# A change to a kernel

A Trainium2 kernel in raw Bass. Each change is traced through the code before it is run; then its result is given, and at the end why.

## The inputs

From the reference program:

~~~python
kernel_name = 'mk_gnn_ffn_d1_gnn_r8_116ae7'
~~~

The reference program's inputs, by name, type and shape:

~~~text
x: float32 [6250, 256]
src: int32 [100000]
dst: int32 [100000]
edge_attr_3: float32 [100000, 3]
L0_gnn_W: float32 [256, 256]
L0_gnn_a_src: float32 [8, 32]
L0_gnn_a_dst: float32 [8, 32]
L0_gnn_edge_W: float32 [256, 3]
L0_gnn_edge_b: float32 [256]
L0_gnn_bias: float32 [256]
L0_ffn_Wr: float32 [256, 8]
L0_ffn_br: float32 [8]
L0_ffn_ln_g: float32 [8, 256]
L0_ffn_ln_b: float32 [8, 256]
L0_ffn_W1: float32 [8, 256, 1024]
L0_ffn_b1: float32 [8, 1024]
L0_ffn_W2: float32 [8, 1024, 256]
L0_ffn_b2: float32 [8, 256]
~~~

## The kernel

This version passes the check below. Parts that the changes do not touch are left out, as marked.

~~~python
from contextlib import ExitStack
import concourse.bass as bass
from concourse import mybir
F32 = mybir.dt.float32
I32 = mybir.dt.int32
ALU = mybir.AluOpType
ACT = mybir.ActivationFunctionType
AX = mybir.AxisListType
ds = bass.ds
P = 128
N, IN, H, D, EF, E = 6250, 256, 8, 32, 3, 100000
X, HID, TOPK = 8, 1024, 2
HD = H * D
KH = IN // P
HW = H * (D + 1)
HS = HD + H
J = -(-N // P)
# ... lines 18 to 20 left out
U = 2
UE = U * P
CS = 8
CT = CS * U
SLOTS = -(-(-(-E // UE) + J - 1) // CS) * CS
PAIRS = SLOTS - J + 1
T = PAIRS * U
NCH = SLOTS // CS
EP = T * P
R = 8
SG = -(-SLOTS // P)
TS = SLOTS * U
# ... lines 33 to 38 stand in the diff
XS_TILES = MOE_TILES + 2
AHEAD = 3
LIST_TILES = MOE_TILES + AHEAD + 1
LN_EPS = 1e-5
BIG = 1.5e38
assert GROUPS * GT == J and SLOTS % CS == 0 and RING % 2 == 0
H_AT = 0
W1_AT = 0
W1_WORDS = KH * X * HID
W2_AT = W1_AT + W1_WORDS
W2_WORDS = HID // P * X * IN
ACC_AT = W2_AT + W2_WORDS
# ... lines 51 to 53 left out
REST_AT = ACC_AT + ACC_WORDS
# ... lines 55 to 63 left out
def semaphores(nc, ctx, *names):
    return [ctx.enter_context(nc.semaphore(n)) for n in names]
def merge_stats(nc, dve, st, mv, turn, merged, var_made):
    nc.vector.tensor_tensor(mv[:, 0, :], st[:, :, 1], st[:, :, 4], ALU.add).then_inc(merged, 1)
    nc.vector.tensor_tensor(mv[:, 1, :], st[:, :, 1], st[:, :, 4], ALU.subtract).then_inc(merged, 1)
    nc.vector.tensor_tensor(mv[:, 2, :], st[:, :, 2], st[:, :, 5], ALU.add).then_inc(merged, 1)
    dve.wait_ge(merged, turn * 4 + 2)
    nc.vector.tensor_tensor(mv[:, 1, :], mv[:, 1, :], mv[:, 1, :], ALU.mult).then_inc(merged, 1)
    nc.vector.tensor_scalar(mv[:, 4, :], mv[:, 0, :], 0.5, None, ALU.mult)
    dve.wait_ge(merged, turn * 4 + 4)
    nc.vector.scalar_tensor_tensor(mv[:, 3, :], mv[:, 1, :], IN / 4.0, mv[:, 2, :], ALU.mult, ALU.add).then_inc(var_made, 1)
def prepare(nc, c, d):
    with ExitStack() as ctx:
# ... lines 77 to 87 stand in the diff
            def __init__(self, start, end):
                self.at, self.end = start, end
            def take(self, n, rows=slice(0, P)):
                self.at += n
                assert self.at <= self.end
                return c.arena[rows, self.at - n:self.at]
        work, lists = Region(H_AT + J * HS, ACC_AT), Region(ACC_AT, REST_AT)
        row = slice(0, 1)
        h_all = c.h_all
# ... lines 97 to 100 left out
        zeros = work.take(UE)
        below = work.take(PAIRS)
        slot_id, t_col, t_col_i, j_col, j_col_i = (work.take(SG) for _ in range(5))
        st = work.take(GT * 6).rearrange("p (k s) -> p k s", k=GT)
        mv = work.take(5 * GT).rearrange("p (s k) -> p s k", k=GT)
        sd, rs = work.take(GT), work.take(GT)
        xn = work.take(GT * IN).rearrange("p (k i) -> p k i", k=GT)
        xT = work.take(3 * IN).rearrange("p (b i) -> p b i", b=3)
        hi_row, hi_tile, iota_t, val_row = (work.take(PAIRS, row) for _ in range(4))
        p_int, p_by32, p_by8 = (work.take(1) for _ in range(3))
# ... lines 111 to 117 stand in the diff
        eps = c.eps
        pairs = dict(k=U)
        dst_pairs, src_pairs, ea_pairs = (table.rearrange("(s k) e -> s (k e)", **pairs) for table in (d.dst_rows, d.src_rows, d.ea_rows))
        ps = c.psum
        XT, HB, VAL, WA = 0, 3, 6, 7
        WA_COL = (PAIRS // 2)
        bank = lambda k: 2 if k == GT - 1 else k % 2
        block = ctx.enter_context(nc.Block())
        @block.gpsimd
        def _(pool):
# ... lines 128 to 133 left out
            pool.iota(slot_id, [[P, SG]], base=0, channel_multiplier=1, **ia).then_inc(consts_made, 1)
            pool.iota(p_int.bitcast(I32), [[0, 1]], base=0, channel_multiplier=1).then_inc(consts_made, 1)
            pool.iota(bo_row.rearrange("p (x r h) -> p x r h", x=2, h=H), [[-4, 2], [0, 4], [1, H]], base=0, channel_multiplier=0, **ia).then_inc(consts_made, 1)
            pool.iota(low_row.rearrange("p (t h) -> p t h", h=H), [[0, CT], [1, H]], base=0, channel_multiplier=0, **ia).then_inc(consts_made, 1)
            pool.wait_ge(t_made, 2)
            for g in range(SG):
# ... lines 140 to 144 left out
        def _(sp):
            with nc.allow_non_contiguous_dma(reason="last target of each edge pair"):
                sp.dma_start(hi_row.bitcast(I32), dst_pairs.rearrange("s e -> e s")[UE - 1:UE, :]).then_inc(hi_loaded, 16)
# ... lines 148 to 167 left out
            sp.dma_start(d.rel[1:1 + SG * P, :].rearrange("(g p) e -> p g e", p=P), rel).then_inc(rel_stored, 16)
            sp.wait_ge(tiles_gathered, 16 * 3 * SG)
            for g in range(SG):
                of = ea_rows[:, g, :].rearrange("p (k f e) -> p k f e", k=U, f=EF + 1)
                to = d.ea_slots[:, g * P:(g + 1) * P, :].rearrange("f p (k e) -> p k f e", k=U)
                for k in range(U):
                    sp.dma_start(to[:, k], of[:, k]).then_inc(lists_stored, 16)
            sp.wait_ge(rel_stored, 16)
            sp.wait_ge(zeros_stored, 64)
# ... lines 177 to 184 stand in the diff
        def _(act):
            act.sem_inc(h_copied, 2)
            act.dma_start(w_nat, d.W.rearrange("(k p) i -> p k i", p=P)).then_inc(w_loaded, 16)
# ... lines 188 to 196 stand in the diff
            act.dma_start(c.ln_g[:, :, :], d.ln_gT.rearrange("(k p) e -> p k e", p=P)).then_inc(small_loaded, 16)
            act.dma_start(c.ln_b[:, :, :], d.ln_bT.rearrange("(k p) e -> p k e", p=P)).then_inc(small_loaded, 16)
            def deviation(i):
                act.wait_ge(var_made, i + 1)
                nc.scalar.activation(sd, mv[:, 3, :], ACT.Sqrt, bias=eps[:, :], scale=1.0 / IN).then_inc(sd_made, 1)
            def take_xT(i, k):
                act.wait_ge(xT_made, i * GT + (k + 1))
                act.wait_ge(h_made, i * GT + (k + 1))
                nc.scalar.copy(xT[:, bank(k), :], ps[:, XT + bank(k), 0:IN]).then_inc(xT_copied, 1)
# ... lines 206 to 222 left out
        def _(pe):
# ... lines 224 to 261 left out
            for n, (rows, made) in enumerate(((rel, rel_made), (src_f, src_made))):
                pe.wait_ge(made, 1)
                for q in range(2):
                    if n:
                        pe.wait_ge(turned_back, q + 1)
                    for m in range(4):
                        last = nc.tensor.transpose(ps[:, VAL + q, m * P:(m + 1) * P], rows[:, 2 * q + m // U, m % U * P:(m % U + 1) * P], c.ident[:, :])
                    last.then_inc(turned, 1)
# ... lines 270 to 275 stand in the diff
            dve.wait_ge(consts_made, 9)
            nc.vector.tensor_scalar(c.ident[:, :], c.iota_row[:, :], c.iota_p[:, :], None, ALU.is_equal).then_inc(c.consts_ready, 1)
            nc.vector.tensor_scalar(c.tri[:, :], c.iota_row[:, :], c.iota_p[:, :], None, ALU.is_gt).then_inc(c.consts_ready, 1)
            dve.wait_ge(hi_loaded, 16)
            nc.vector.tensor_scalar(hi_tile.bitcast(I32), hi_row.bitcast(I32), 7, None, ALU.logical_shift_right).then_inc(hi_tile_made, 1)
            nc.vector.tensor_scalar(p_by32.bitcast(I32), p_int.bitcast(I32), 5, None, ALU.logical_shift_right).then_inc(derived, 1)
            nc.vector.tensor_scalar(p_by8.bitcast(I32), p_int.bitcast(I32), 3, None, ALU.logical_shift_right).then_inc(derived, 1)
            dve.wait_ge(hi_tile_made, 1)
            nc.vector.tensor_tensor(val_row, hi_tile.bitcast(I32), iota_t, ALU.add).then_inc(hi_row_made, 1)
            dve.wait_ge(derived, 2)
            nc.vector.tensor_copy(p_by32_f, p_by32.bitcast(I32)).then_inc(derived, 1)
            nc.vector.tensor_copy(p_by8_f, p_by8.bitcast(I32)).then_inc(derived, 1)
            nc.vector.tensor_scalar(c.low_t[:, :], low_row[0:H, :], c.iota_p[0:H, :], None, ALU.is_equal)
            dve.wait_ge(derived, 4)
            nc.vector.scalar_tensor_tensor(p_low, p_by8_f, -float(H), c.iota_p[:, :], ALU.mult, ALU.add).then_inc(derived, 1)
            nc.vector.tensor_scalar(c.block_ones[:, :], bo_row, p_by32_f, None, ALU.is_equal)
            nc.vector.tensor_scalar(c.tile_mask[:, :], c.iota_row[:, 0:CT], p_by8_f, None, ALU.is_equal)
            dve.wait_ge(derived, 5)
# ... lines 294 to 319 left out
            for g in range(SG):
# ... lines 321 to 326 left out
            dve.wait_ge(counted, SG)
            nc.vector.tensor_scalar(t_col, t_col, float(PAIRS - 1), None, ALU.min).then_inc(t_capped, 1)
            dve.wait_ge(t_capped, 1)
            nc.vector.tensor_tensor(j_col, slot_id, t_col, ALU.subtract).then_inc(j_made, 1)
            nc.vector.tensor_copy(t_col_i.bitcast(I32), t_col).then_inc(t_made, 1)
            dve.wait_ge(j_made, 1)
            nc.vector.tensor_scalar(j_col_i.bitcast(I32), j_col, float(HS), None, ALU.mult).then_inc(t_made, 1)
            nc.vector.tensor_scalar(j_col, j_col, float(P), None, ALU.mult).then_inc(j_made, 1)
            for i in range(2, GROUPS):
# ... lines 336 to 348 stand in the diff
                    dve.wait_ge(turned, 2 * n + q + 1)
                    to = cols[:, q * 4 * P:(q + 1) * 4 * P].rearrange("p (g s k) -> p g k s", s=P, k=U)
                    of = ps[:, VAL + q, 0:4 * P].rearrange("p (g k s) -> p g k s", s=P, k=U)
                    for g in range(2):
                        if n:
                            last = nc.vector.tensor_copy(to[:, g], of[:, g])
# ... lines 355 to 363 stand in the diff
            dve.wait_ge(turned_back, 4)
def load_words(nc, row, engine):
    _, values = nc.values_load_multi_w_load_instructions(
        row, engines=(engine,), min_val=0, max_val=(J - 1) * HS,
        skip_runtime_bounds_check_because="t(s) is capped at PAIRS - 1, and s - t(s) lies from 0 to J - 1 as targets lie below N")
    return values
def edges(nc, c, d):
    with ExitStack() as ctx:
        (hd_done, enc_done, red_done, agg_done, back_done, turned, chained, spread, factored, flipped) = semaphores(
            nc, ctx, "g_hd", "g_enc", "g_red", "g_agg", "g_back", "g_turned", "g_chained", "g_spread", "g_factored", "g_flipped")
# ... lines 374 to 382 stand in the diff
        link_loaded = semaphores(nc, ctx, "g_link0", "g_link1")
        h_all = c.h_all
        acc = c.acc
        at, end = H_AT + J * HS, ACC_AT
        def take(n, rows=slice(0, P)):
            nonlocal at
            at += n
            assert at <= end
            return c.arena[rows, at - n:at]
        renc = take(RENC * 2 * 512).rearrange("p (b x e) -> p b x e", b=RENC, x=2)
        oht = take(OT * 4 * UE).rearrange("p (b e) -> p b e", b=OT)
        ea = take(2 * 512).rearrange("p (b e) -> p b e", b=2)
        hj = take(HJ * HD).rearrange("p (b n) -> p b n", b=HJ)
        assert at >= XB_AT + XB * GT * IN
        rows = take(RING * U * HS).rearrange("p (r k n) -> p r k n", r=RING, k=U)
        at, end = REST_AT, ARENA
# ... lines 399 to 410 stand in the diff
        ps = c.psum
        ENC, HDT, AGG, SM = 0, 4, 6, 7
        TAIL = SLOTS - LAG
        sums_bank = lambda a: HDT if a > TAIL and (a - TAIL) % 2 else AGG
        ends = top[:, 0:P:P - 1]
        block = ctx.enter_context(nc.Block())
        def parts(ch):
            cut = min(CS, RING - ch * CS % RING)
            return [(0, cut)] + ([(cut, CS)] if cut < CS else [])
        def ring(ch, u0, u1):
            r0 = (ch * CS + u0) % RING
            return rows[:, r0:r0 + u1 - u0, :, :].rearrange("p r k n -> p (r k) n")
        @block.gpsimd
        def _(pool):
            pool.wait_ge(c.rows_stored, 16 * GROUPS)
            for s in range(SLOTS):
                half = s // 4
                if s % 4 == 0 and half >= 2:
                    pool.wait_ge(gathered[(half - 2) % GATS], ((half - 2) // GATS + 1) * 4 * U * 16)
                if s >= RING:
                    pool.wait_ge(agg_done, s - RING + 1)
                for k in range(U):
                    pool.indirect_dma_start(rows[:, s % RING, k, :], None, d.h_tab[:, :],
                                            bass.IndirectOffsetOnAxis(ap=c.src[:, s * U + k:s * U + k + 1], axis=0)).then_inc(gathered[half % GATS], 16)
        @block.sync
        def _(sp):
            def targets(half):
                if half >= OT:
                    sp.wait_ge(hd_done, 4 * (half - OT + 1))
                    sp.wait_ge(first_kept, (half - OT) // 2 + 1)
                sp.dma_start(oht[:, half % OT, :].rearrange("p (s e) -> p s e", e=UE), d.rel[1 + half * 4:1 + half * 4 + 4, :].partition_broadcast(P)
                             ).then_inc(rel_loaded[half % OT], 16)
# ... lines 443 to 458 stand in the diff
            targets(1)
            targets(2)
# ... lines 461 to 466 stand in the diff
                attributes(half)
                if half + 1 < HALVES:
                    targets(half + 1)
                if half % 2 and half // 2 + 1 < NCH:
                    links(half // 2 + 1)
            sp.wait_ge(hd_done, SLOTS)
            sp.wait_ge(alpha_made, 2 * NCH)
            for b in range(XB):
# ... lines 475 to 479 left out
        def _(act):
            def node_rows(s, js):
                if s >= HJ:
                    act.wait_ge(hd_done, (s - HJ) // 2 * 2 + 2)
                nc.scalar.copy(hj[:, s % HJ, :], h_all[:, ds(js[s % CS], HD)]).then_inc(hj_made, 1)
            def relu(g):
                half, y = divmod(g, 2)
                act.wait_ge(enc_done, half + 1)
# ... lines 488 to 490 left out
            def one_hot(a):
                if a >= OH:
                    act.wait_ge(agg_done, a - OH + 1)
                for k in range(U):
                    nc.scalar.activation(oh[:, a % OH, k, :], c.iota_row[:, :], ACT.Square, bias=c.nrel[:, a * U + k:a * U + k + 1]).then_inc(square_made, 1)
                act.wait_ge(square_made, U * (a + 1))
# ... lines 497 to 509 left out
            def exponent(ch):
                act.wait_ge(shifted, ch + 1)
                nc.scalar.activation(ex, ex, ACT.Exp).then_inc(exp_made, 1)
            def weights(ch):
                act.wait_ge(flipped, ch + 1)
                for n, (u0, u1) in enumerate(parts(ch)):
                    last = nc.scalar.copy(ring(ch, u0, u1)[:, :, HD:HS], ps[:, SM, P + u0 * U * H:P + u1 * U * H].rearrange("p (t h) -> p t h", h=H))
                last.then_inc(ex_made, 1)
            js = load_words(nc, c.slot_j[0:1, 0:CS], mybir.EngineType.Activation)
            node_rows(0, js)
            node_rows(1, js)
            for i in range(NCH + 2):
                for k in range(CS):
                    s, a, ch = CS * i + k, CS * i + k - LAG, i - 1
# ... lines 524 to 536 left out
                            relu(4 * i + k // 2)
                        if k == 1:
                            first_edge(i)
                    if s + 2 < SLOTS:
                        if (s + 2) % CS == 0:
                            js = load_words(nc, c.slot_j[0:1, s + 2:s + 2 + CS], mybir.EngineType.Activation)
                        node_rows(s + 2, js)
                    if 0 <= a + 2 < SLOTS:
                        one_hot(a + 2)
# ... lines 546 to 555 stand in the diff
                half, u = divmod(s // 2 * 2, 4)
                x = s % 2
                if u == 0 and x == 0:
                    pe.wait_ge(oht_made, half + 1)
                if x == 0:
                    pe.wait_ge(hj_made, s + 2)
                if s >= 2:
                    pe.wait_ge(prod_made, s - 1)
                for y in range(2):
                    last = nc.tensor.matmul(ps[:, HDT + x, y * UE:(y + 1) * UE], hj[:, (s // 2 * 2 + y) % HJ, x * P:(x + 1) * P],
                                            oht[:, half % OT, (u + y) * UE:(u + y + 1) * UE], start=True, stop=True)
                last.then_inc(hd_done, 1)
            def reduce(ch):
                pe.wait_ge(prod_made, CS * (ch + 1))
# ... lines 570 to 576 left out
            def aggregate(a):
# ... lines 578 to 583 left out
                for k in range(U):
                    last = nc.tensor.matmul(ps[:, sums_bank(a), 0:HS], oh[:, a % OH, k, :], rows[:, a % RING, k, :], start=(k == 0), stop=(k == U - 1))
# ... lines 586 to 594 left out
            def chain(ch):
                pe.wait_ge(ends_made, ch + 1)
                nc.tensor.matmul(ps[0:H, SM, 0:2 * CT], c.low[:, :], by_tile, start=True, stop=True).then_inc(chained, 1)
            def join(ch):
                pe.wait_ge(chain_scanned, 2 * ch + 2)
                nc.tensor.matmul(ps[:, SM, 0:2 * CT], c.low_t[:, :], c_top, start=True, stop=True).then_inc(spread, 1)
            def factors(ch):
                pe.wait_ge(diag_made, ch + 1)
                nc.tensor.matmul(ps[:, SM, 0:H], c.ones[0:H, :], diag, start=True, stop=True).then_inc(factored, 1)
            def to_rows(ch):
                pe.wait_ge(exp_made, ch + 1)
                pe.wait_ge(scale_made, ch + 1)
                nc.tensor.transpose(ps[:, SM, P:2 * P], ex, c.ident[:, :]).then_inc(flipped, 1)
            encode(0)
            for i in range(NCH + 2):
                for k in range(CS):
                    s, a, ch = CS * i + k, CS * i + k - LAG, i - 1
# ... lines 612 to 636 left out
        def _(dve):
            def select(half):
                dve.wait_ge(rel_loaded[half % OT], (half // OT + 1) * 16)
                nc.vector.tensor_scalar(oht[:, half % OT, :], oht[:, half % OT, :], c.iota_p[:, :], None, ALU.is_equal).then_inc(oht_made, 1)
# ... lines 641 to 643 left out
                dve.wait_ge(hd_done, s + 1)
                part = renc[:, g % RENC, x, :]
                nc.vector.scalar_tensor_tensor(part, part, c.a_dst[:, x:x + 1], ps[:, HDT + x, :], ALU.add, ALU.mult).then_inc(prod_made, 1)
            def message(a):
                if a % CS == 0:
                    dve.wait_ge(ex_made, a // CS + 1)
                part = rows[:, a % RING, :, :]
                nc.vector.tensor_tensor(part[:, :, 0:HD].rearrange("p k (h f) -> p k h f", h=H), part[:, :, 0:HD].rearrange("p k (h f) -> p k h f", h=H),
                                        part[:, :, HD:HS].unsqueeze(3).to_broadcast([P, U, H, D]), ALU.mult).then_inc(msg_made, 1)
# ... lines 653 to 666 stand in the diff
                if a % CS == 0 and a:
                    dve.wait_ge(rescaled, 2 * (a // CS))
                a_j = acc[:, ds(js[a % CS], HS)]
                nc.vector.tensor_tensor(a_j, a_j, ps[:, sums_bank(a), 0:HS], ALU.add).then_inc(acc_made, 1)
            def logits(ch):
                dve.wait_ge(back_done, ch + 1)
                for half in (2 * ch, 2 * ch + 1):
                    dve.wait_ge(gathered[half % GATS], (half // GATS + 1) * 4 * U * 16)
                sums = ps[:, SM, :].rearrange("p (m g r h) -> p g m r h", m=4, g=4, r=4)
# ... lines 676 to 678 left out
                                                   ring(ch, u0, u1)[:, :, HD:HS].rearrange("p (g m) h -> p g m h", m=4), ALU.add)
                last.then_inc(alpha_made, 1)
                dve.wait_ge(alpha_made, 2 * ch + 1)
                nc.vector.scalar_tensor_tensor(alpha, alpha, 0.2, alpha, ALU.mult, ALU.max).then_inc(alpha_made, 1)
            def running_max(values, ch, n):
                b = ch % 2
                nc.vector.tensor_tensor_scan(fwd, link[:, b, 0:P], values, -BIG, ALU.min, ALU.max).then_inc(scanned, 1)
                dve.wait_ge(scanned, 4 * ch + n + 1)
                nc.vector.tensor_tensor_scan(top[:, ::-1], link[:, b, 1:P + 1][:, ::-1], fwd[:, ::-1], -BIG, ALU.min, ALU.max).then_inc(scanned, 1)
# ... lines 688 to 694 stand in the diff
            def chain_tiles(ch):
                b = ch % 2
                before = c_fwd[:, 1 - b, 2 * CT - 1:2 * CT]
                dve.wait_ge(chained, ch + 1)
                nc.vector.tensor_tensor_scan(c_fwd[:, b, :], chain_link[:, b, 0:2 * CT], ps[0:H, SM, 0:2 * CT], before, ALU.min, ALU.max).then_inc(chain_scanned, 1)
                dve.wait_ge(chain_scanned, 2 * ch + 1)
                nc.vector.tensor_tensor_scan(c_top[:, ::-1], chain_link[:, b, 1:2 * CT + 1][:, ::-1], c_fwd[:, b, ::-1], -BIG, ALU.min, ALU.max
                                             ).then_inc(chain_scanned, 1)
                dve.wait_ge(chain_scanned, 2 * ch + 2)
                if ch:
                    dve.wait_ge(diag_made, ch)
                nc.vector.tensor_scalar(fall, before, c_top[:, 0:1], 0.0, ALU.subtract, ALU.min).then_inc(fall_made, 1)
            def shift(ch):
                dve.wait_ge(spread, ch + 1)
                nc.vector.tensor_tensor(picks.rearrange("p (q t) -> p q t", q=2), ps[:, SM, 0:2 * CT].rearrange("p (t q) -> p q t", q=2),
                                        c.tile_mask[:, :].unsqueeze(1).to_broadcast([P, 2, CT]), ALU.mult).then_inc(joined, 1)
                dve.wait_ge(joined, 2 * ch + 1)
                nc.vector.tensor_reduce(ends, picks.rearrange("p (q t) -> p q t", q=2), AX.X, ALU.add).then_inc(joined, 1)
                dve.wait_ge(joined, 2 * ch + 2)
                running_max(top, ch, 2)
                nc.vector.tensor_tensor(ex, leaky, top, ALU.subtract).then_inc(shifted, 1)
            def fall_factors(ch):
                dve.wait_ge(factor_made, ch + 1)
                eye = c.ident[0:H, 0:H]
                nc.vector.scalar_tensor_tensor(diag, eye, fall, eye, ALU.mult, ALU.subtract).then_inc(diag_made, 1)
            def node_scale(ch):
                dve.wait_ge(factored, ch + 1)
                dve.wait_ge(first_kept, ch + 1)
                nc.vector.tensor_scalar(scale, ps[:, SM, 0:H], first[:, ch % 2:ch % 2 + 1], 1.0, ALU.mult, ALU.add).then_inc(scale_made, 1)
            def rescale(ch, j):
                dve.wait_ge(scale_made, ch + 1)
                dve.wait_ge(acc_made, CS * ch)
                a_j = acc[:, ds(j, HD)].rearrange("p (h f) -> p h f", h=H)
# ... lines 728 to 735 stand in the diff
            dve.wait_ge(c.prev_loaded, 16)
# ... lines 737 to 743 stand in the diff
                    now = 0 <= ch < NCH
                    if 0 <= a - 1 < SLOTS:
                        if k == 1:
                            js = load_words(nc, c.slot_j[0:1, a - 1:a - 1 + CS], mybir.EngineType.DVE)
                        take_sums(a - 1, js)
                    if now:
                        if k == 2:
                            logits(ch)
# ... lines 752 to 760 left out
                    if k == 0 and 1 <= ch - 1 < NCH:
                        j = load_words(nc, c.slot_j[0:1, CS * (ch - 1):CS * (ch - 1) + 1], mybir.EngineType.DVE)[0]
# ... lines 763 to 774 left out
def attend(nc, c, d):
    with ExitStack() as ctx:
        (den_step, biased, mean_made, x2_made, stats, merged, var_made, sd_made, scale_made, xn_made, xT_made, xT_copied, logits_made, logits_copied) = semaphores(
            nc, ctx, "t_den", "t_biased", "t_mean", "t_x2", "t_stats", "t_merged", "t_var", "t_sd", "t_scale", "t_xn", "t_xT", "t_xTc", "t_lg", "t_lgc")
        x_loaded = c.x_loaded
        x2_stored, xn_stored = semaphores(nc, ctx, *[f"t_x2st{b}" for b in range(XB)]), semaphores(nc, ctx, "t_xnst0", "t_xnst1")
# ... lines 781 to 784 left out
        def take(n):
            nonlocal at
            at += n
            assert at <= end
            return c.arena[:, at - n:at]
# ... lines 790 to 804 left out
        def group(i):
            return slice(i * GT * P, (i + 1) * GT * P)
# ... lines 807 to 822 left out
        def _(act):
# ... lines 824 to 834 left out
            for i in range(GROUPS):
                deviations(i)
                act.wait_ge(scale_made, 4 * (i + 1))
# ... lines 838 to 872 left out
        def _(dve):
# ... lines 874 to 878 left out
            def add_bias(i):
                dve.wait_ge(x_loaded[i % XB], 16 * (i // XB + 1))
                nc.vector.tensor_tensor(x2[i % XB], x2[i % XB], c.gnn_bias[:, :].unsqueeze(1).to_broadcast([P, GT, IN]), ALU.add).then_inc(biased, 1)
            def mean_of_rows(i):
# ... lines 883 to 885 left out
                nc.vector.tensor_tensor(att.rearrange("p (k h f) -> p k h f", k=GT, h=H), sums[:, i * GT:(i + 1) * GT, 0:HD].rearrange("p k (h f) -> p k h f", h=H),
                                        den[:, i * GT:(i + 1) * GT, :].unsqueeze(3).to_broadcast([P, GT, H, D]), ALU.mult).then_inc(mean_made, 1)
# ... lines 888 to 898 left out
            def scales(i):
# ... lines 900 to 902 left out
                nc.vector.reciprocal(rs, sd).then_inc(scale_made, 1)
                dve.wait_ge(scale_made, 4 * i + 1)
                nc.vector.tensor_tensor(shift[:, 0, :], mv[:, 4, :], rs[:, 1, :], ALU.mult).then_inc(scale_made, 1)
                nc.vector.tensor_tensor(l_scale[:, i * GT:(i + 1) * GT], sd[:, 1, :], rs[:, 0, :], ALU.mult).then_inc(scale_made, 1)
                dve.wait_ge(scale_made, 4 * i + 2)
                nc.vector.tensor_scalar(shift[:, 0, :], shift[:, 0, :], -1.0, None, ALU.mult).then_inc(scale_made, 1)
# ... lines 909 to 921 left out
            dve.wait_ge(scale_made, 4 * GROUPS)
            jx = lambda ap: ap.rearrange("p (j e) -> p j e", e=X)
            nc.vector.tensor_tensor(jx(logits), jx(ps[:, LG, 0:J * X]), l_scale.unsqueeze(2).to_broadcast([P, J, X]), ALU.mult).then_inc(logits_copied, 1)
            dve.wait_ge(logits_copied, 1)
            nc.vector.tensor_tensor(jx(logits), jx(logits), c.br[:, :].unsqueeze(1).to_broadcast([P, J, X]), ALU.add).then_inc(logits_copied, 1)
            dve.wait_ge(logits_copied, 2)
def route(nc, c, d):
    with ExitStack() as ctx:
        (iotas, step, p_made, ranks, gates_stored, list_step, rows_made, tiles_made, picked, listed) = semaphores(
# ... lines 931 to 934 left out
        def take(n):
            nonlocal at
            at += n
            assert at <= LOGITS_AT
            return c.arena[:, at - n:at]
        same, score_, oh1, oh2, rest, total, before, tile_of = (take(C) for _ in range(8))
# ... lines 941 to 947 left out
        over_x = lambda ap: ap.unsqueeze(2).to_broadcast([P, J, X])
        over_j = lambda ap: ap.unsqueeze(1).to_broadcast([P, J, X])
# ... lines 950 to 1005 left out
        def _(dve):
# ... lines 1007 to 1038 left out
            nc.vector.tensor_tensor(m, count.unsqueeze(2).to_broadcast([P, X, J]), tile_start.unsqueeze(1).to_broadcast([P, X, J]),
# ... lines 1040 to 1047 left out
            nc.vector.tensor_tensor(u, tile_id.unsqueeze(2).to_broadcast([P, XS_TILES, X]), upto.unsqueeze(1).to_broadcast([P, XS_TILES, X]),
# ... lines 1049 to 1076 left out
            for i in range(COLS // ROWS):
                cols = slice(i * ROWS, (i + 1) * ROWS)
                if i >= 2:
                    dve.wait_ge(picked, (i - 1) * ROWS)
                nc.vector.tensor_tensor(in_tile[:, i % 2], columns.unsqueeze(1).to_broadcast([P, ROWS, LIST_TILES]),
                                        tile_no[:, cols].unsqueeze(2).to_broadcast([P, ROWS, LIST_TILES]), ALU.is_equal).then_inc(tiles_made, 1)
                if i >= 2:
                    dve.wait_ge(listed, (i - 1) * ROWS)
                nc.vector.tensor_tensor(in_row[:, i % 2], c.iota_row[:, :].unsqueeze(1).to_broadcast([P, ROWS, P]),
                                        row_no[:, cols].unsqueeze(2).to_broadcast([P, ROWS, P]), ALU.is_equal).then_inc(rows_made, 1)
# ... lines 1087 to 1093 left out
            nc.vector.tensor_copy(c.first_rows, token[:, 0:AHEAD].bitcast(I32)).then_inc(list_step, 1)
            for n, (ap, on) in enumerate(((token, AHEAD), (token, 0), (code, 0))):
                nc.vector.tensor_copy(c.lists[:, :, n], ap[:, on:on + MOE_TILES].bitcast(I32)).then_inc(list_step, 1)
# ... lines 1097 to 1101 left out
def experts(nc, c, d):
    with ExitStack() as ctx:
        (x_loaded0, x_loaded1, b2_loaded, xT_made, xT_copied, w_copied, b1_turned, b1_made, up_done, gelu_done, down_done, sum_made, y_made, gate_done, idx_copied, table_loaded) = semaphores(
            nc, ctx, "e_x0", "e_x1", "e_b2", "e_xT", "e_xTc", "e_w", "e_b1t", "e_b1", "e_up", "e_gelu", "e_down", "e_sum", "e_y", "e_gate", "e_idx", "e_table")
        gate_loaded, y_stored = semaphores(nc, ctx, "e_gat0", "e_gat1"), semaphores(nc, ctx, "e_yst0", "e_yst1")
# ... lines 1107 to 1111 left out
        def take(n, rows=slice(0, P)):
            nonlocal at
            at += n
            assert at <= LOGITS_AT
            return c.arena[rows, at - n:at]
# ... lines 1117 to 1128 left out
        lists = c.lists.rearrange("p u n -> p (u n)")
        block = ctx.enter_context(nc.Block())
        @block.sync
        def _(sp):
            sp.dma_start(b2, d.b2.rearrange("e n -> (e n)").partition_broadcast(P)).then_inc(b2_loaded, 16)
        @block.gpsimd
        def _(pool):
# ... lines 1136 to 1159 left out
            rows_of(c.first_rows[:, 0:1], 0)
            rows_of(c.first_rows[:, 1:2], 1)
            pool.wait_ge(xT_made, 1)
            rows_of(c.first_rows[:, 2:3], 0)
# ... lines 1164 to 1248 left out
        def _(dve):
# ... lines 1250 to 1269 left out
            def tile(i, b, prepare_next=True):
# ... lines 1271 to 1273 left out
                nc.vector.tensor_copy(c.idx[:, b, 0:3], lists[:, ds((i * 2 + b) * 3, 3)]).then_inc(idx_copied, 1)
# ... lines 1275 to 1294 left out
def program(nc, d):
    c = Chip()
    with ExitStack() as ctx:
        def sb(name, shape, dt=F32):
            return ctx.enter_context(nc.sbuf_tensor(name, shape, dt))
# ... lines 1300 to 1309 left out
        c.ew = sb("ew", [P, P])
        c.w2 = c.arena[:, W2_AT:W2_AT + W2_WORDS].rearrange("p (e h n) -> p e h n", e=X, n=IN)
        c.x2 = [c.arena[:, XB_AT + b * GT * IN:XB_AT + (b + 1) * GT * IN].rearrange("p (k i) -> p k i", k=GT) for b in range(XB)]
        c.x_loaded = semaphores(nc, ctx, *[f"x_loaded{b}" for b in range(XB)])
# ... lines 1314 to 1318 left out
        c.tile_mask = sb("tile_mask", [P, CT])
        c.src = sb("src", [P, SG * UE], I32)
        c.nrel = sb("nrel", [P, SG * UE])
        c.slot_j = sb("slot_j", [1, SG * P], I32)
# ... lines 1323 to 1328 left out
        c.gate = sb("gate", [1, 1])
        c.place_i = sb("place_i", [P, TOPK * J], I32)
        c.lists = c.src[:, 0:3 * MOE_TILES].rearrange("p (u n) -> p u n", n=3)
        c.first_rows = c.src[:, 3 * MOE_TILES:3 * MOE_TILES + AHEAD]
        c.tile_e = sb("tile_e", [1, XS_TILES], I32)
        (c.consts_ready, c.w1_loaded, c.w2_loaded, c.b1_loaded) = semaphores(nc, ctx, "consts_ready", "w1_loaded", "w2_loaded", "b1_loaded")
        (c.rows_stored, c.lists_stored, c.links_stored, c.rel_stored, c.prev_loaded) = semaphores(
            nc, ctx, "rows_stored", "lists_stored", "links_stored", "rel_stored", "prev_loaded")
# ... lines 1337 to 1343 stand in the diff
        d.gates = nc.dram_tensor("gates", [TOPK * (NP + P), 1], F32)
        for stage in STAGES:
            stage(nc, c, d)
def kernel(**inputs):
    import numpy as np
    import concourse.bacc as bacc
    from concourse.bass_utils import run_bass_kernel_spmd as run
    f = np.float32
    x = np.concatenate([np.asarray(inputs["x"]), np.zeros((NP - N, IN), f)])
    src = np.concatenate([np.asarray(inputs["src"]), np.zeros(EP - E, np.int32)])
    dst = np.concatenate([np.asarray(inputs["dst"]), np.full(EP - E, NP - 1, np.int32)])
    ea = np.zeros((EF + 1, EP), f)
    ea[:EF, :E] = np.asarray(inputs["edge_attr_3"]).T
    ea[EF] = 1.0
    W = np.ascontiguousarray(inputs["L0_gnn_W"])
    a_bd = np.zeros((H, D, 2, H), f)
# ... lines 1360 to 1362 left out
    ew = np.zeros((EF + 1, H, D + 1), f)
    ew[:EF, :, :D] = np.asarray(inputs["L0_gnn_edge_W"]).T.reshape(EF, H, D)
    ew[EF, :, :D] = np.asarray(inputs["L0_gnn_edge_b"]).reshape(H, D)
    ew[EF, :, D] = 1.0
    arrays = {
        "x": x, "src_rows": src.reshape(T, P), "src_cols": np.concatenate([src.reshape(T, P).T, np.zeros((P, R), np.int32)], axis=1), "dst_rows": dst.reshape(T, P),
        "ea_rows": ea.reshape(EF + 1, T, P).swapaxes(0, 1).reshape(T, (EF + 1) * P), "W": W, "WT": W.T, "a_bd": a_bd.reshape(HD, 2 * H), "ew": ew.reshape(EF + 1, HW),
# ... lines 1370 to 1378 left out
    for name, a in arrays.items():
        d.__dict__[name] = nc.dram_tensor(f"in_{name}", a.shape, mybir.dt.from_np(a.dtype), kind="ExternalInput").ap()
    d.out = nc.dram_tensor("out_rows", (NP + P, IN), F32, kind="ExternalOutput").ap()
# ... lines 1382 to 1384 left out
~~~

## The check

Each version is built for the chip and then run in the instruction-level simulator with its race detector on. The run must end, and the outputs must be finite and agree with the reference within bounds. A version can fail by a data race, a semaphore race, a deadlock, NaN or inf, wrong values, a read of memory that it has not written, or a refusal by the build. The simulator fills memory that was never written with NaN and refuses most reads of bytes that still belong to an earlier tile. The race detector takes semaphore waits and drains, with what follows from them, as order. Queue order serves between TensorE's matmuls and transposes, except in the row-tile case below; on another engine it does not order a compute instruction's write after an earlier compute instruction's read, whatever the distance. It also counts as data races, when nothing orders them, two engines on one PSUM bank and 32-partition quadrant, reads included; two matmuls from different row tiles of one tiling mode into one bank and quadrant; and two Pool instructions in which different Q7 cores both read or both write the same 16 partitions, the cores being counted from each operand's start partition. A wait on an engine's compute instruction covers its earlier compute instructions. Most reads of SBUF or PSUM bytes last written under another tensor's name are refused, padding included.

## Change 1, to the kernel above

~~~diff
--- before.py
+++ after.py
@@ -33,6 +33,9 @@
 HALVES = 2 * NCH
 RING, RENC, HJ, OH, OT = 18, 5, 4, 4, 3
 LAG = 2 * CS
+EA_STEP = 32 // (EF + 1)
+ENDS = 2 * CT
+LW = ENDS + 1 + P + 1
 GATS = 6
 MOE_TILES = (TOPK * NP + X * (P - 1)) // P
 assert MOE_TILES % 2
@@ -77,11 +80,11 @@
         (consts_made, zeros_made, w_loaded, small_loaded, hi_loaded, hi_tile_made, hi_row_made, val_in_psum, below_made, counted,
          t_capped, j_made, t_made, t_stored, t_loaded, wa_made, wa_copied, stats, merged, var_made, sd_made, rs_made, xn_made,
          xT_made, xT_copied, h_made, h_copied, zeros_stored, tiles_gathered, rel_made, src_made, turned,
-         turned_back, derived, links_made, ends_same) = semaphores(
+         turned_back, derived, links_made, ends_same, ew_cleared) = semaphores(
             nc, ctx, "p_consts", "p_zeros", "p_w", "p_small", "p_hi", "p_hitile", "p_hirow", "p_val", "p_below", "p_counted",
             "p_tcap", "p_j", "p_tmade", "p_tstored", "p_tloaded", "p_wa", "p_wacopied", "p_stats", "p_merged", "p_var", "p_sd", "p_rs",
             "p_xn", "p_xT", "p_xTcopied", "p_h", "p_hcopied", "p_zerost", "p_tilegat", "p_rel", "p_srcf",
-            "p_turned", "p_back", "p_derived", "p_links", "p_endsame")
+            "p_turned", "p_back", "p_derived", "p_links", "p_endsame", "p_ewzero")
         rows_stored, lists_stored, rel_stored, prev_loaded = c.rows_stored, c.lists_stored, c.rel_stored, c.prev_loaded
         x_loaded = semaphores(nc, ctx, *[f"p_x{i}" for i in range(GROUPS)])
         class Region:
@@ -111,7 +114,7 @@
         p_by32_f, p_by8_f, p_low = (work.take(1) for _ in range(3))
         bo_row, low_row = work.take(2 * 32), work.take(P)
         dst_rows, src_rows, rel, src_f, ea_rows = (lists.take(SG * n).rearrange("p (g e) -> p g e", g=SG) for n in (UE, UE, UE, UE, (EF + 1) * UE))
-        link = lists.take(SG * UE)
+        link = lists.take(SG * U * LW)
         ends = lists.take(SG * 4).rearrange("p (g q) -> p g q", q=4)
         prev = lists.take(SG)
         c.rel, c.ends, c.prev = rel, ends, prev
@@ -177,8 +180,8 @@
             with nc.allow_non_contiguous_dma(reason="last target of the slot before"):
                 sp.dma_start(prev, d.rel[0:SG * P, UE - 1:UE].rearrange("(g p) e -> p (g e)", p=P)).then_inc(prev_loaded, 16)
             tables(GROUPS - 1)
-            sp.wait_ge(links_made, 3)
-            sp.dma_start(d.link.rearrange("(g p k) e -> p g (k e)", p=P, k=U), link.rearrange("p (g e) -> p g e", g=SG)).then_inc(c.links_stored, 16)
+            sp.wait_ge(links_made, 4)
+            sp.dma_start(d.link.rearrange("(g p k) w -> p g (k w)", p=P, k=U), link.rearrange("p (g w) -> p g w", g=SG)).then_inc(c.links_stored, 16)
             sp.wait_ge(t_loaded, 16)
             sp.wait_ge(small_loaded, 16 * 9)
         @block.scalar
@@ -188,9 +191,10 @@
             act.dma_start(a_bd, d.a_bd.rearrange("(k p) h -> p k h", p=P)).then_inc(w_loaded, 16)
             for k in range(KH):
                 act.dma_start(rhs_h[:, k, 0:HD], d.WT[k * P:(k + 1) * P, :]).then_inc(w_loaded, 16)
+            act.wait_ge(ew_cleared, 1)
             for r in range(4):
                 heads = d.ew.rearrange("f (h d) -> f h d", d=D + 1)[:, r % 2 * 4:r % 2 * 4 + 4, 0:D]
-                act.dma_start(c.ew[32 * r:32 * r + EF + 1, :].rearrange("f (h d) -> f h d", d=D), heads).then_inc(small_loaded, 16)
+                act.dma_start(c.ew[32 * r:32 * r + 32:EA_STEP, :].rearrange("f (h d) -> f h d", d=D), heads).then_inc(small_loaded, 16)
             act.dma_start(c.gnn_bias[:, :], d.gnn_bias.partition_broadcast(P)).then_inc(small_loaded, 16)
             act.dma_start(c.wr[:, :, :], d.Wr.rearrange("(k p) e -> p k e", p=P)).then_inc(small_loaded, 16)
             act.dma_start(c.br[:, :], d.br.partition_broadcast(P)).then_inc(small_loaded, 16)
@@ -270,6 +274,7 @@
         @block.vector
         def _(dve):
             dve.sem_inc(xT_copied, 2)
+            nc.vector.memset(c.ew[:, :], 0.0).then_inc(ew_cleared, 1)
             nc.vector.memset(zeros, 0.0).then_inc(zeros_made, 1)
             dve.wait_ge(w_loaded, 16 * (2 + KH))
             nc.vector.tensor_reduce(c.a_dst[:, :], a_bd[:, :, H:2 * H], AX.X, ALU.add)
@@ -336,13 +341,16 @@
                 dve.wait_ge(x_loaded[i], 16)
             with dve.Fori(1, GROUPS - 1) as i:
                 next_group(i)
+            link_rows = link.rearrange("p (t w) -> p t w", w=LW)
+            nc.vector.memset(link_rows[:, :, 0:ENDS + 2], -BIG).then_inc(links_made, 1)
+            nc.vector.memset(link_rows[:, :, LW - 1:LW], -BIG).then_inc(links_made, 1)
             dve.wait_ge(tiles_gathered, 16 * 3 * SG)
             dve.wait_ge(j_made, 2)
             nc.vector.tensor_tensor(rel, dst_rows.bitcast(I32), j_col.unsqueeze(2).to_broadcast([P, SG, UE]), ALU.subtract).then_inc(rel_made, 1)
             nc.vector.tensor_copy(src_f, src_rows.bitcast(I32)).then_inc(src_made, 1)
             dve.wait_ge(rel_made, 1)
             tiles = rel.rearrange("p g (k e) -> p (g k) e", k=U)
-            links = link.rearrange("p (t e) -> p t e", e=P)
+            links = link_rows[:, :, ENDS + 1:ENDS + 1 + P]
             nc.vector.tensor_tensor(links[:, :, 1:P], tiles[:, :, 1:P], tiles[:, :, 0:P - 1], ALU.is_equal).then_inc(links_made, 1)
             for n, cols in enumerate((c.nrel, c.src)):
                 for q in range(2):
@@ -355,9 +363,8 @@
                         else:
                             last = nc.vector.tensor_scalar(to[:, g], of[:, g], -1.0, None, ALU.mult)
                     last.then_inc(turned_back, 1)
-            dve.wait_ge(links_made, 1)
+            dve.wait_ge(links_made, 3)
             nc.vector.tensor_scalar(links[:, :, 1:P], links[:, :, 1:P], -0.5, 2 * BIG, ALU.add, ALU.mult).then_inc(links_made, 1)
-            nc.vector.memset(links[:, :, 0:1], -BIG).then_inc(links_made, 1)
             for q in range(1, 4):
                 nc.vector.tensor_tensor(ends[:, :, q], rel[:, :, (0, 0, P - 1, P)[q]], rel[:, :, (0, P - 1, P, UE - 1)[q]], ALU.is_equal).then_inc(ends_same, 1)
             dve.wait_ge(ends_same, 3)
@@ -374,9 +381,9 @@
         (hj_made, relu_done, square_made, oh_made, red_taken, leaky_made, factor_made, exp_made, ex_made, first_kept) = semaphores(
             nc, ctx, "g_hj", "g_relu", "g_square", "g_oh", "g_redtaken", "g_leaky", "g_factor", "g_exp", "g_ex", "g_first")
         (oht_made, prod_made, msg_made, acc_made, alpha_made, scanned, ends_made, chain_scanned, fall_made,
-         joined, shifted, diag_made, scale_made, rescaled, cleared, ends_listed) = semaphores(
+         joined, shifted, diag_made, scale_made, rescaled, cleared, ends_listed, ea_cleared) = semaphores(
             nc, ctx, "g_oht", "g_prod", "g_msg", "g_acc", "g_alpha", "g_scanned", "g_ends", "g_cscanned", "g_fall",
-            "g_joined", "g_shifted", "g_diag", "g_scale", "g_rescaled", "g_cleared", "g_endl")
+            "g_joined", "g_shifted", "g_diag", "g_scale", "g_rescaled", "g_cleared", "g_endl", "g_eazero")
         gathered = semaphores(nc, ctx, *[f"g_gat{k}" for k in range(GATS)])
         rel_loaded = semaphores(nc, ctx, *[f"g_rel{b}" for b in range(OT)])
         ea_loaded = semaphores(nc, ctx, "g_ea0", "g_ea1")
@@ -399,12 +406,12 @@
         oh = take(OH * UE).rearrange("p (b k n) -> p b k n", b=OH, k=U)
         red = take(512)
         alpha, leaky, fwd, top, ex = (take(P) for _ in range(5))
-        link = take(2 * (P + 1)).rearrange("p (b e) -> p b e", b=2)
+        link_rows = take(2 * LW).rearrange("p (b w) -> p b w", b=2)
+        link, chain_link = link_rows[:, :, ENDS + 1:LW], link_rows[0:H, :, 0:ENDS + 1]
         by_tile, picks = take(2 * CT), take(2 * CT)
         scale = take(H)
         first = take(2)
         heads = slice(0, H)
-        chain_link = take(2 * (2 * CT + 1), heads).rearrange("p (b e) -> p b e", b=2)
         c_fwd = take(2 * 2 * CT, heads).rearrange("p (b e) -> p b e", b=2)
         c_top = take(2 * CT, heads)
         fall, diag = take(1, heads), take(H, heads)
@@ -443,16 +450,16 @@
             def attributes(half):
                 if half >= 2:
                     sp.wait_ge(enc_done, half - 1)
-                for r in range(4):
-                    y = half * 4 + r // 2 * 2
-                    sp.dma_start(ea[32 * r:32 * r + EF + 1, half % 2, :].rearrange("p (s e) -> p s e", e=UE), d.ea_slots[:, y:y + 2, :]
+                for y in range(2):
+                    slots = half * 4 + y * 2
+                    sp.dma_start(ea[64 * y:64 * y + 64:EA_STEP, half % 2, :], d.ea_slots[:, slots:slots + 2, :].rearrange("f s e -> f (s e)").unsqueeze(0).to_broadcast([2, EF + 1, 2 * UE])
                                  ).then_inc(ea_loaded[half % 2], 16)
             def links(ch):
                 if ch >= 2:
                     sp.wait_ge(shifted, ch - 1)
-                sp.dma_start(link[:, ch % 2, 0:P], d.link[ch * CT:(ch + 1) * CT, :].unsqueeze(1).to_broadcast([CT, H, P])).then_inc(link_loaded[ch % 2], 16)
-                sp.dma_start(chain_link[:, ch % 2, 0:2 * CT], d.ends[ch * 2 * CT:(ch + 1) * 2 * CT].partition_broadcast(H)).then_inc(link_loaded[ch % 2], 16)
+                sp.dma_start(link_rows[:, ch % 2, :], d.link[ch * CT:(ch + 1) * CT, :].unsqueeze(1).to_broadcast([CT, H, LW])).then_inc(link_loaded[ch % 2], 16)
             sp.wait_ge(c.lists_stored, 16 * U * SG)
+            sp.wait_ge(ea_cleared, 1)
             attributes(0)
             targets(0)
             attributes(1)
@@ -461,6 +468,8 @@
             sp.wait_ge(ends_listed, 2)
             sp.dma_start(d.ends.rearrange("(g p q) -> p g q", p=P, q=4), c.ends).then_inc(c.links_stored, 16)
             sp.wait_ge(c.links_stored, 32)
+            sp.dma_start(d.link.rearrange("(h t) w -> h t w", t=CT)[:, 0, 0:ENDS], d.ends.rearrange("(h q) -> h q", q=ENDS)).then_inc(c.links_stored, 16)
+            sp.wait_ge(c.links_stored, 48)
             links(0)
             links(1)
             for half in range(2, HALVES):
@@ -546,10 +555,10 @@
         @block.tensor
         def _(pe):
             def encode(half):
-                pe.wait_ge(ea_loaded[half % 2], (half // 2 + 1) * 4 * 16)
+                pe.wait_ge(ea_loaded[half % 2], (half // 2 + 1) * 2 * 16)
                 pe.wait_ge(relu_done, 2 * half) if half else None
                 for r in range(4):
-                    rows_r = slice(32 * r, 32 * r + EF + 1)
+                    rows_r = slice(32 * r, 32 * r + EA_STEP * EF + 1)
                     last = nc.tensor.matmul(ps[:, ENC + r, :], c.ew[rows_r, :], ea[rows_r, half % 2, :], start=True, stop=True)
                 last.then_inc(enc_done, 1)
             def expand(s):
@@ -653,14 +662,14 @@
             def clear_sums(k):
                 if k == 0:
                     dve.wait_ge(c.lists_stored, 16 * U * SG)
-                    dve.wait_ge(c.links_stored, 32)
+                    dve.wait_ge(c.links_stored, 48)
                     dve.wait_ge(c.rel_stored, 16)
                     dve.wait_ge(ends_listed, 2)
                 n = ACC_WORDS // CS
                 nc.vector.memset(acc[:, k * n:(k + 1) * n], 0.0).then_inc(cleared, 1)
             def take_sums(a, js):
                 if a == 0:
-                    dve.wait_ge(cleared, 3 + CS)
+                    dve.wait_ge(cleared, 1 + CS)
                 dve.wait_ge(agg_done, a + 1)
                 if a:
                     dve.wait_ge(acc_made, a)
@@ -688,7 +697,7 @@
                 dve.wait_ge(scanned, 4 * ch + n + 2)
             def tile_ends(ch):
                 dve.wait_ge(leaky_made, ch + 1)
-                dve.wait_ge(link_loaded[ch % 2], (ch // 2 + 1) * 32)
+                dve.wait_ge(link_loaded[ch % 2], (ch // 2 + 1) * 16)
                 running_max(leaky, ch, 0)
                 nc.vector.tensor_tensor(by_tile.rearrange("p (t q) -> p t q", q=2), c.tile_mask[:, :].unsqueeze(2).to_broadcast([P, CT, 2]),
                                         ends.unsqueeze(1).to_broadcast([P, CT, 2]), ALU.mult).then_inc(ends_made, 1)
@@ -728,8 +737,7 @@
                 nc.vector.tensor_tensor(a_j, a_j, scale.unsqueeze(2).to_broadcast([P, H, D]), ALU.mult).then_inc(rescaled, 1)
                 d_j = acc[:, ds(j + HD, H)]
                 nc.vector.tensor_tensor(d_j, d_j, scale, ALU.mult).then_inc(rescaled, 1)
-            nc.vector.memset(link[:, :, P:P + 1], -BIG).then_inc(cleared, 1)
-            nc.vector.memset(chain_link[:, :, 2 * CT:2 * CT + 1], -BIG).then_inc(cleared, 1)
+            nc.vector.memset(ea, 0.0).then_inc(ea_cleared, 1)
             nc.vector.memset(c_fwd, -BIG).then_inc(cleared, 1)
             select(0)
             select(1)
@@ -737,7 +745,7 @@
             nc.vector.tensor_tensor(c.ends[:, :, 0], c.prev, c.rel[:, :, 0], ALU.is_equal).then_inc(ends_listed, 1)
             dve.wait_ge(ends_listed, 1)
             nc.vector.tensor_scalar(c.ends, c.ends, -0.5, 2 * BIG, ALU.add, ALU.mult).then_inc(ends_listed, 1)
-            dve.wait_ge(cleared, 3)
+            dve.wait_ge(cleared, 1)
             for i in range(NCH + 2):
                 for k in range(CS):
                     s, a, ch = CS * i + k, CS * i + k - LAG, i - 1
@@ -1337,7 +1345,7 @@
         d.h_tab = nc.dram_tensor("h_tab", [NP, HS], F32)
         d.slot_j = nc.dram_tensor("slot_j_list", [SG * P], I32)
         d.rel = nc.dram_tensor("rel_list", [1 + SG * P, UE], F32)
-        d.link = nc.dram_tensor("link_list", [SG * P * U, P], F32).ap()
+        d.link = nc.dram_tensor("link_list", [SG * P * U, LW], F32).ap()
         d.ends = nc.dram_tensor("end_list", [SG * P * 4], F32).ap()
         d.ea_slots = nc.dram_tensor("ea_slots", [EF + 1, SG * P, UE], F32)
         d.xn = nc.dram_tensor("xn", [NP + P, IN], F32)
~~~

### Trace

**Step 1. The hunks in order.**
- Constants: EA_STEP = 32 // 4 = 8, ENDS = 2·16 = 32, LW = 32+1+128+1 = 162.
- `prepare` semaphores: ew_cleared is added, with a name for it.
- `link` in `lists` grows from SG·UE = 1024 to SG·U·LW = 4·2·162 = 1296 words.
- The sync store of `link` waits links_made 4 and writes rows of 162 words.
- Activation queue: a wait on ew_cleared; `c.ew` rows now 8 apart.
- Vector: memset of `c.ew`; two memsets of link borders moved ahead of the link compute; links_made counts change.
- `edges`: ea_cleared; `link` and `chain_link` become views of one `link_rows`.
- `attributes`: two DMAs in place of four. `links`: one in place of two.
- A DRAM to DRAM copy of `d.ends` into `d.link`, links_stored to 48.
- `encode`: K = 25 rows, wait count 2·16. `clear_sums` waits 48; `cleared` counts drop by two; link_loaded counts 16 a turn.
- `d.link` has LW columns.

**Step 2. Constants and space.** ceil(100000/256) = 391, J = 49, 391+48 = 439, so SLOTS = 440, NCH = 55, HALVES = 110, SG = 4, CT = 16. The visible `lists` takes are 4·(4·256 + 4·256) = 8192, then 1296, 16 and 4, in all 9508 words; ACC_WORDS stands in an omitted line, but growth is 272 words. In `edges` the old takes were 2·129 + 2·33 = 324 words; the new one is 2·162 = 324. Nothing moves there.

**Step 3. Is every column of a link row written before the store?** With t = 8 rows per partition, `link_rows[:, :, 0:ENDS + 2]` covers columns 0..33 and `LW - 1:LW` column 161. `links` is columns 33..160, so `links[:, :, 1:P]` is 34..160. The union is 0..161. links_made runs 1, 2 (memsets), 3 (is_equal), then `dve.wait_ge(links_made, 3)` orders the in-place tensor_scalar after the is_equal, making 4. Does the tensor_scalar spoil the -BIG in column 33? It starts at 34, so the dropped later memset is not missed. `sp.wait_ge(links_made, 4)` can be met only by all four increments. The store view is [128, 4, 324] on both sides, with k and w merging since a row is 162 words; row (g·128+p)·2+k takes words (g·2+k)·162, as before.

**Step 4. `c.ew`.** The Vector memset is the first real Vector instruction, with nothing in front of it but `sem_inc`, so `act.wait_ge(ew_cleared, 1)` cannot block. DMA for r writes rows 32r, 32r+8, 32r+16, 32r+24: four rows for f = 0..3, [4,4,32] both sides. For r = 3 the rows are 96..120. Is a partition step of 8 legal? The Trainium skill, in its SBUF page, holds compute operands to a one-row step in dim 0; its DMA page says the DGE takes the partition from dim 0 only and faults partition steps in later dims. Here the step is in dim 0 of a DMA, so neither rule is broken. small_loaded still gets 4+5 = 9 increments of 16, which matches `16 * 9`.

**Step 5. `attributes`.** For y = 0 the destination is rows 0,8,..,56 (8 rows), for y = 1 rows 64..120. The source is [2,4,512], broadcast index x outermost, so flat row 4x+f lands on partition 64y + 32x + 8f. That is quadrant r = 2y+x with f at 8f, matching `c.ew`. The slots are half·4+2y; the old code used half·4 + r//2·2, the same. For half 109 the slots are 436..439, inside 512. Do [8,512] and [2,4,512] count as agreeing shapes? Both have 4096 elements, and the unchanged form of `link` pairs [128,128] with [16,8,128], so the builder takes this kind. The destination keeps a single partition dim.

**Step 6. Unfilled rows in the contraction.** `rows_r` is 32r..32r+24, K = 25, inside a 32-row tile. Who writes rows between the eights? `ew`: the memset. `ea`: `nc.vector.memset(ea, 0.0).then_inc(ea_cleared, 1)`, all 128 partitions and both buffers. `sp.wait_ge(ea_cleared, 1)` stands before `attributes(0)`, so the DMA follows the memset, and PE's wait on ea_loaded carries that order. Later DMAs touch only the eights, so the zeros stay and add nothing. The four matmuls go to banks ENC+0..3, apart from one another.

The wait is (half//2+1)·32: half 0 → 32 on ea0, half 2 → 64, half 109 → 55·32 on ea1. Two DMAs give 32 a turn, and half's DMAs are issued after enc_done half-1, that is after encode(half-2). No later transfer can fill an earlier count.

The x loads into the same arena bytes come after hd_done SLOTS, and on the sync queue after ea_cleared, so the memset cannot meet them.

**Step 7. The end copy.** links_stored: the prepare store gives 16, the `d.ends` store 16. `sp.wait_ge(c.links_stored, 32)` needs both whole. Then `d.link` as [64,16,162], row 0, columns 0..31, takes `d.ends` as [64,32]; 2048 words fill both. The write over columns 0..31 follows the -BIG store by that wait, and the read of `d.ends` follows its store. The wait for 48 precedes `links(0)`. Can 48 be met another way? The third 16 comes only from this copy.

Does anything block it? The sync queue waits ends_listed 2, which Vector makes ahead of its main loop, after select(0) and select(1), whose targets were issued earlier. `clear_sums` waits 48 inside that loop, so there is no cycle.

**Step 8. Loading and using links.** `links(ch)` puts row t on partitions 8t..8t+7. Partitions 0..7 hold row t = 0 of chunk ch, with ends 32ch..32ch+31 in columns 0..31: what `chain_link` had. Column 32 is -BIG, the old border; column 161 is `link[..., P]`, also -BIG. The removed edge memsets are thus replaced by data in each load. Column 33 is the first link, -BIG as before.

One DMA a chunk: link_loaded (ch//2+1)·16; ch 0 → 16, ch 2 → 32, ch 54 → 28·16. Overwrite for ch waits shifted ch-1, after shift(ch-2). Were all reads of that buffer done? The scans of `link` are waited by scanned, those of `chain_link` by chain_scanned 2ch+2, ahead of the subtract that raises shifted. Closed.

**Step 9. `cleared`.** Now c_fwd gives 1; `dve.wait_ge(cleared, 1)` is met before any clear_sums, and take_sums(0) waits 1+8 = 9, with eight memsets from clear_sums. Its calls are in omitted lines, but CS of them matched the old 3+CS. clear_sums overwrites `link`, `ends` and `prev` in the acc area: their DMA readers are covered by 48, and `c.ends` and `c.prev` readers by ends_listed.

**Step 10. Weighing.** No fault appeared. The riskiest new access is the matmul reading 25 rows of `ea` of which 21 come from the memset only; `sp.wait_ge(ea_cleared, 1)` together with the ea_loaded wait closes it. What remains is a small doubt over the stepped partition destination paired with a source of another rank. The forecast is a pass.

Verdict before the run: it passes the check (chance of passing: 88 in 100).

### Result

The version passed the check.

## Why change 1 passed

A near version was refused by the build:

~~~text
AssertionError: Cannot rearrange SBTensorHandle or PSumTensorHandle across different partitions
  line 1386, in kernel: program(nc, d)
  line 1350, in program: stage(nc, c, d)
  line 399, in edges: ea_blocks = ea.rearrange("(r q) b e -> r q b e", q=32)
~~~

From that version to this one (the hunks that bear on the fault; 8 others are left out):

~~~diff
--- before.py
+++ after.py
@@ -34,4 +34,5 @@
 RING, RENC, HJ, OH, OT = 18, 5, 4, 4, 3
 LAG = 2 * CS
+EA_STEP = 32 // (EF + 1)
 ENDS = 2 * CT
 LW = ENDS + 1 + P + 1
@@ -191,7 +192,8 @@
             for k in range(KH):
                 act.dma_start(rhs_h[:, k, 0:HD], d.WT[k * P:(k + 1) * P, :]).then_inc(w_loaded, 16)
+            act.wait_ge(ew_cleared, 1)
             for r in range(4):
                 heads = d.ew.rearrange("f (h d) -> f h d", d=D + 1)[:, r % 2 * 4:r % 2 * 4 + 4, 0:D]
-                act.dma_start(c.ew[32 * r:32 * r + EF + 1, :].rearrange("f (h d) -> f h d", d=D), heads).then_inc(small_loaded, 16)
+                act.dma_start(c.ew[32 * r:32 * r + 32:EA_STEP, :].rearrange("f (h d) -> f h d", d=D), heads).then_inc(small_loaded, 16)
             act.dma_start(c.gnn_bias[:, :], d.gnn_bias.partition_broadcast(P)).then_inc(small_loaded, 16)
             act.dma_start(c.wr[:, :, :], d.Wr.rearrange("(k p) e -> p k e", p=P)).then_inc(small_loaded, 16)
@@ -273,4 +275,5 @@
         def _(dve):
             dve.sem_inc(xT_copied, 2)
+            nc.vector.memset(c.ew[:, :], 0.0).then_inc(ew_cleared, 1)
             nc.vector.memset(zeros, 0.0).then_inc(zeros_made, 1)
             dve.wait_ge(w_loaded, 16 * (2 + KH))
@@ -397,5 +400,4 @@
         oht = take(OT * 4 * UE).rearrange("p (b e) -> p b e", b=OT)
         ea = take(2 * 512).rearrange("p (b e) -> p b e", b=2)
-        ea_blocks = ea.rearrange("(r q) b e -> r q b e", q=32)
         hj = take(HJ * HD).rearrange("p (b n) -> p b n", b=HJ)
         assert at >= XB_AT + XB * GT * IN
@@ -449,7 +451,7 @@
                 if half >= 2:
                     sp.wait_ge(enc_done, half - 1)
-                by_block = d.ea_slots[:, half * 4:half * 4 + 4, :].rearrange("f (y s) e -> y f (s e)", y=2)
                 for y in range(2):
-                    sp.dma_start(ea_blocks[2 * y:2 * y + 2, 0:EF + 1, half % 2, :], by_block[y:y + 1].to_broadcast([2, EF + 1, 2 * UE])
+                    slots = half * 4 + y * 2
+                    sp.dma_start(ea[64 * y:64 * y + 64:EA_STEP, half % 2, :], d.ea_slots[:, slots:slots + 2, :].rearrange("f s e -> f (s e)").unsqueeze(0).to_broadcast([2, EF + 1, 2 * UE])
                                  ).then_inc(ea_loaded[half % 2], 16)
             def links(ch):
@@ -458,4 +460,5 @@
                 sp.dma_start(link_rows[:, ch % 2, :], d.link[ch * CT:(ch + 1) * CT, :].unsqueeze(1).to_broadcast([CT, H, LW])).then_inc(link_loaded[ch % 2], 16)
             sp.wait_ge(c.lists_stored, 16 * U * SG)
+            sp.wait_ge(ea_cleared, 1)
             attributes(0)
             targets(0)
@@ -557,5 +559,5 @@
                 pe.wait_ge(relu_done, 2 * half) if half else None
                 for r in range(4):
-                    rows_r = slice(32 * r, 32 * r + EF + 1)
+                    rows_r = slice(32 * r, 32 * r + EA_STEP * EF + 1)
                     last = nc.tensor.matmul(ps[:, ENC + r, :], c.ew[rows_r, :], ea[rows_r, half % 2, :], start=True, stop=True)
                 last.then_inc(enc_done, 1)
@@ -736,4 +738,5 @@
                 d_j = acc[:, ds(j + HD, H)]
                 nc.vector.tensor_tensor(d_j, d_j, scale, ALU.mult).then_inc(rescaled, 1)
+            nc.vector.memset(ea, 0.0).then_inc(ea_cleared, 1)
             nc.vector.memset(c_fwd, -BIG).then_inc(cleared, 1)
             select(0)
~~~

The tight place is loading two 32-row blocks of `ea` with one DMA. The near version split the partition axis, `ea.rearrange("(r q) b e -> r q b e", q=32)`, and the build stopped there: "Cannot rearrange SBTensorHandle or PSumTensorHandle across different partitions". The message gives the deciding rule: this rearrange may not split partitions. The Trainium skill's DMA page says an access whose later dim steps whole partitions builds and runs but mis-addresses; here the builder refused the view itself, earlier than that page describes.

The passing version keeps one partition dim: `ea[64 * y:64 * y + 64:EA_STEP, half % 2, :]`, 8 rows stepping 8. Source row 4x+f lands on partition 64y+32x+8f, where `c.ew` holds f under the same step.

The price is that `encode` reads 25 rows, `EA_STEP * EF + 1`, of which 4 per block are loaded. The other 21 are zero through `nc.vector.memset(ea, 0.0).then_inc(ea_cleared, 1)` and the `c.ew` memset; `sp.wait_ge(ea_cleared, 1)` and `act.wait_ge(ew_cleared, 1)` put the loads after them. A version that reads the 25 rows without those memsets or waits was not run.

The trace in hindsight. No step that the verdict rests on proved false. In step 2 "Nothing moves there" is wrong: the total stays at 324 words, but `by_tile`, `picks`, `scale` and `first` now lie 66 words later, since `chain_link` was taken after them; the views move with them and the pass shows no harm. Step 5 decided it: the destination keeps a single partition dim, with rows 0,8,..,56 for y = 0; step 6 closed the 21 unloaded rows. The result settles the doubt kept in steps 5 and 10, whether the builder and simulator take [8,512] against [2,4,512]: they do. It settles nothing about the chip. Step 6 on the later x loads and step 9 on the calls of `clear_sums` rested on left-out lines; step 2 left the total space open for the same reason.

To carry over. When DMAs into separate partition blocks are merged, check that the SBUF side stays one stepped slice of dim 0 and is not rearranged across partitions; then check that the skipped rows a matmul now contracts over are zeroed in both operands before the loads.
